# A change to a kernel

A Trainium2 kernel in Tile for eight cores. Each change is traced through the code before it is run; then its result is given, and at the end why.

## The inputs

From the reference program:

~~~python
kernel_name = 'mk_decoder_postln_d1_seqx_r8_268561'
~~~

The reference program's inputs, by name, type and shape, before any split over the cores:

~~~text
x: bfloat16 [16, 128, 256]
ctx_2048: bfloat16 [16, 128, 256]
L0_attn_Wq: bfloat16 [256, 256]
L0_attn_bq: bfloat16 [256]
L0_attn_Wk: bfloat16 [64, 256]
L0_attn_bk: bfloat16 [64]
L0_attn_Wv: bfloat16 [64, 256]
L0_attn_bv: bfloat16 [64]
L0_attn_Wo: bfloat16 [256, 256]
L0_attn_bo: bfloat16 [256]
L0_attn_q_gain: bfloat16 [16]
L0_xattn_time_decay: bfloat16 [256]
L0_xattn_time_first: bfloat16 [256]
L0_ffn_up_weight: bfloat16 [1024, 256]
L0_ffn_down_weight: bfloat16 [256, 1024]
L0_ffn_up_scale: bfloat16 [1024]
L0_ffn_down_scale: bfloat16 [256]
L0_ffn_output_scale: bfloat16 [1]
~~~

## The kernel

This version passes the check below.

~~~python
import numpy as np
import ml_dtypes
from concourse import mybir
from concourse.replica_groups import get_cc_xor_peer_info
BF = mybir.dt.bfloat16
F32 = mybir.dt.float32
ALU = mybir.AluOpType
ACTF = mybir.ActivationFunctionType
AX = mybir.AxisListType
BIG = -1.0e30
NEG = -1.0e38
BOUND_BITS = 0x41400000
def input_shard_spec():
    s = ("core_a", "core_b", "hbm")
    return {"x": (s, None, None), "ctx_2048": (s, None, None)}
def _consts():
    bf = ml_dtypes.bfloat16
    p = np.arange(128)
    inv = 1.0 / 10000.0 ** (np.arange(0, 16, 2, dtype=np.float32) / 16)
    fr = np.outer(p.astype(np.float32), inv).astype(np.float32)
    cos, sin = np.cos(fr), np.sin(fr)
    rope = np.zeros((128, 2, 20, 16), np.float32)
    rope[:, 0, :, :8] = cos[:, None]
    rope[:, 0, :, 8:] = cos[:, None]
    rope[:, 1, :, :8] = sin[:, None]
    rope[:, 1, :, 8:] = -sin[:, None]
    rope[:, :, 16:20] *= 4.0
    r = np.arange(64)
    im = np.zeros((128, 128), np.float32)
    im[:, 0:64] = (p[:, None] % 64) == r[None]
    im[:, 64:128] = np.where((p[:, None] % 64) > r[None], BIG, 0.0)
    sel = np.zeros((8, 12, 128), np.float32)
    for pp in range(2):
        for gp in range(2):
            sel[pp * 4 + 2 * gp, pp * 2 + gp, 0:64] = 1.0
            sel[pp * 4 + 2 * gp + 1, pp * 2 + gp, 64:128] = 1.0
        for g in range(4):
            sel[pp * 4 + g, 4 + pp * 4 + g, :] = 1.0
    cen = np.zeros((128, 2, 256), np.float32)
    for t in range(2):
        cen[p, t, t * 128 + p] = 1.0
    cen -= 1.0 / 256
    return {
        "cen": cen.reshape(128, 512).astype(bf),
        "im": im.astype(bf),
        "rope": rope.reshape(128, 640).astype(bf),
        "sel": sel.reshape(8, 1536).astype(bf),
    }
def kernel(tc, ins, outs):
    nc = tc.nc
    out = outs[0]
    cst = {k: nc.inline_tensor(v, name="c_" + k) for k, v in _consts().items()}
    V, S, G, T = nc.vector, nc.scalar, nc.gpsimd, nc.tensor
    ld, la, lg = nc.sync.dma_start, nc.scalar.dma_start, nc.gpsimd.dma_start
    inp = {k: v[:] for k, v in ins.items()}
    with tc.sbuf_pool(name="cp", bufs=1) as cp, tc.sbuf_pool(name="wk", bufs=2) as wk, \
            tc.psum_pool(name="ps", bufs=2) as ps, tc.manual_schedule():
        im = cp.tile([128, 128], BF, name="im")
        idt = cp.tile([128, 128], BF, name="idt")
        ident = idt[:]
        xt = cp.tile([128, 2, 256], BF, name="xt")
        ct = cp.tile([128, 2, 256], BF, name="ct")
        wq = cp.tile([128, 2, 256], BF, name="wq")
        wkv = cp.tile([128, 256], BF, name="wkv")
        wo = cp.tile([128, 2, 256], BF, name="wo")
        up = cp.tile([128, 8, 256], BF, name="up")
        dn = cp.tile([128, 2, 1024], BF, name="dn")
        rope = cp.tile([128, 2, 20, 16], BF, name="rope")
        sel = cp.tile([128, 12, 128], BF, name="sel")
        brow = cp.tile([128, 384], BF, name="brow")
        bcol = cp.tile([128, 2], BF, name="bcol")
        bot = cp.tile([128, 2, 128], BF, name="bot")
        rows = cp.tile([4, 128], BF, name="rows")
        gain = cp.tile([128, 16], BF, name="gain")
        usb = cp.tile([128, 1024], BF, name="usb")
        dsb = cp.tile([128, 256], BF, name="dsb")
        osb = cp.tile([128, 1], BF, name="osb")
        cen = cp.tile([128, 2, 256], BF, name="cen")
        chk = cp.tile([1, 272], BF, name="chk")
        big = cp.tile([1, 1], F32, name="big")
        tk = [cp.tile([128, 1088], BF, name=f"tk{b}") for b in range(2)]
        warm = cp.tile([128, 512], BF, name="warm")
        V.memset(warm[:], 0.0)
        V.memset(brow[:], 0.0)
        def spin(n, cols=512):
            pw = ps.tile([128, 512], F32, tag="sc", name="pw")
            for i in range(n):
                T.matmul(pw[:, 0:cols], lhsT=warm[:, 0:128], rhs=warm[:, 0:cols], start=True, stop=True)
        spin(4)
        lg(out=wkv[64:128, :], in_=inp["L0_attn_Wv"])
        G.memset(ident, 0.0)
        G.affine_select(out=ident, in_=ident, compare_op=ALU.not_equal, fill=1.0, base=0, pattern=[[-1, 128]],
                        channel_multiplier=1)
        ld(out=xt[:], in_=inp["x"].rearrange("b p d -> p b d"))
        la(out=wq[:], in_=inp["L0_attn_Wq"].rearrange("(t p) d -> p t d", p=128))
        ld(out=wkv[0:64, :], in_=inp["L0_attn_Wk"])
        la(out=chk[:, 16:272], in_=inp["L0_xattn_time_first"].unsqueeze(0))
        S.preload_act_table_set("natural_log_exp_and_others")
        lg(out=brow[0:1, 0:256], in_=inp["L0_attn_bq"].unsqueeze(0))
        lg(out=brow[0:1, 256:320], in_=inp["L0_attn_bk"].unsqueeze(0))
        lg(out=brow[0:1, 320:384], in_=inp["L0_attn_bv"].unsqueeze(0))
        ld(out=rope[:].rearrange("p a h d -> p (a h d)"), in_=cst["rope"][:])
        ld(out=gain[:], in_=inp["L0_attn_q_gain"].partition_broadcast(128))
        ld(out=im[:], in_=cst["im"][:])
        ld(out=up[:, 0:4], in_=inp["L0_ffn_up_weight"].rearrange("(t p) d -> p t d", p=128)[:, 0:4])
        ld(out=wo[:], in_=inp["L0_attn_Wo"].rearrange("(t p) d -> p t d", p=128))
        ld(out=cen[:].rearrange("p t d -> p (t d)"), in_=cst["cen"][:])
        ld(out=rows[0:2, :], in_=inp["L0_xattn_time_decay"].rearrange("(a p) -> a p", p=128))
        ld(out=rows[2:4, :], in_=inp["L0_xattn_time_first"].rearrange("(a p) -> a p", p=128))
        ld(out=bcol[:], in_=inp["L0_attn_bo"].rearrange("(t p) -> p t", p=128))
        ld(out=up[:, 4:8], in_=inp["L0_ffn_up_weight"].rearrange("(t p) d -> p t d", p=128)[:, 4:8])
        ld(out=usb[:], in_=inp["L0_ffn_up_scale"].partition_broadcast(128))
        ld(out=dn[:], in_=inp["L0_ffn_down_weight"].rearrange("(t p) d -> p t d", p=128))
        ld(out=ct[:], in_=inp["ctx_2048"].rearrange("b p d -> p b d"))
        ld(out=dsb[:], in_=inp["L0_ffn_down_scale"].partition_broadcast(128))
        ld(out=osb[:], in_=inp["L0_ffn_output_scale"].partition_broadcast(128))
        ones = cp.tile([128, 128], BF, name="ones")
        V.memset(ones[:], 1.0)
        eps = cp.tile([128, 2], F32, name="eps")
        V.memset(eps[:, 0:1], 16 * 1.1920929e-07)
        V.memset(eps[:, 1:2], 1e-5)
        nm = [cp.tile([128, 2, 128], BF, name=f"nm{b}") for b in range(2)]
        ka = [cp.tile([128, 4, 64], BF, name=f"ka{b}") for b in range(2)]
        kb = [cp.tile([128, 4, 128], BF, name=f"kb{b}") for b in range(2)]
        va = [cp.tile([128, 2, 2, 17], BF, name=f"va{b}") for b in range(2)]
        vb = [cp.tile([128, 4, 17], BF, name=f"vb{b}") for b in range(2)]
        for b in range(2):
            V.memset(tk[b][:, 512:1088], 0.0)
            V.memset(kb[b][64:128, :, 0:64], 0.0)
            V.memset(va[b][:], 0.0)
            V.memset(va[b][0:64, :, 0, 16:17], 1.0)
            V.memset(va[b][64:128, :, 1, 16:17], 1.0)
            V.memset(vb[b][:, :, 16:17], 1.0)
        every = [cp.tile([128, 8, 256], BF, name=f"every{b}") for b in range(2)]
        def clear(eng, h, a, n):
            eng.memset(every[h][:].bitcast(F32)[:, a:a + n, :], 0.0)
        clear(V, 0, 1, 5)
        xT = [cp.tile([128, 2, 192], BF, name=f"xT{b}") for b in range(2)]
        wT = cp.tile([128, 2, 384], BF, name="wT")
        for b in range(2):
            pt = ps.tile([128, 2, 128], BF, tag="tp", name="pt")
            for t in range(2):
                T.transpose(pt[:, t, :], xt[:, b, t * 128:(t + 1) * 128], ident)
            V.tensor_copy(out=xT[b][:, :, 64:192], in_=pt[:])
            V.tensor_copy(out=xT[b][:, :, 0:64], in_=pt[:, :, 0:64])
        for t in range(2):
            pt = ps.tile([128, 384], BF, tag=("sc", "st")[t], name="pt")
            for e in range(2):
                T.transpose(pt[:, e * 128:(e + 1) * 128], wq[:, e, t * 128:(t + 1) * 128], ident)
            T.transpose(pt[:, 256:384], wkv[:, t * 128:(t + 1) * 128], ident)
            (V.tensor_copy if t else S.copy)(out=wT[:, t, :], in_=pt[:])
        def spread_bo():
            G.tensor_copy(out=bot[:], in_=bcol[:].unsqueeze(2).to_broadcast([128, 2, 128]))
        def mask_rows(b):
            for c in range(2):
                G.tensor_copy(out=tk[b][:, c * 512:c * 512 + 512].rearrange("p (j x) -> p j x", x=128)[:, :, 64:128],
                              in_=im[:, c * 64:64 + c * 64].unsqueeze(1).to_broadcast([128, 4, 64]))
        wdec = cp.tile([128, 2, 130], F32, name="wdec")
        exq = [cp.tile([128, 2, 130], BF, name=f"exq{b}") for b in range(2)]
        evq = [cp.tile([128, 2, 130], BF, name=f"evq{b}") for b in range(2)]
        G.memset(wdec[:], 0.0)
        for b in range(2):
            G.memset(exq[b][:], 0.0)
            G.memset(evq[b][:], 0.0)
        V.tensor_copy(out=chk[:, 0:16], in_=gain[0:1, :])
        V.tensor_reduce(out=big[:], in_=chk[:], axis=AX.X, op=ALU.max, apply_absolute_value=True)
        for c, eng in enumerate((V, G)):
            eng.tensor_mul(out=rope[:, c, 0:16, :], in0=rope[:, c, 0:16, :],
                           in1=gain[:].unsqueeze(2).to_broadcast([128, 16, 16]))
        mask_rows(0)
        qkb = [cp.tile([128, 20, 16], BF, name=f"qkb{b}") for b in range(2)]
        pqs = []
        def project():
            pqs.clear()
            for b in range(2):
                pq = ps.tile([128, 320], F32, tag="acc", name="pq")
                T.matmul(pq[:], lhsT=xT[b][:, 0, 64:192], rhs=wT[:, 0, 0:320], start=True, stop=False)
                T.matmul(pq[:], lhsT=xT[b][:, 1, 64:192], rhs=wT[:, 1, 0:320], start=False, stop=False)
                T.matmul(pq[:], lhsT=ones[:], rhs=brow[:, 0:320], start=False, stop=True)
                pqs.append(pq)
        def project_v():
            pv = ps.tile([128, 2, 2, 64], F32, tag="st", name="pv")
            for b in range(2):
                for h, lo in enumerate((64, 0)):
                    for t in range(2):
                        T.matmul(pv[:, b, h, :], lhsT=xT[b][:, t, lo:lo + 128], rhs=wT[:, t, 320:384], start=(t == 0), stop=False)
                    T.matmul(pv[:, b, h, :], lhsT=ones[:], rhs=brow[:, 320:384], start=False, stop=True)
            pqs.append(pv)
        def head_norm(b):
            pq = pqs[b]
            sq = wk.tile([128, 320], F32, name="sq")
            ss = wk.tile([128, 20], F32, name="ss")
            rr = wk.tile([128, 20], F32, name="rr")
            t1 = wk.tile([128, 20, 16], BF, name="t1")
            t2 = wk.tile([128, 20, 16], BF, name="t2")
            S.activation(out=sq[:], in_=pq[:], func=ACTF.Square)
            yield
            S.copy(out=qkb[b][:].rearrange("p h d -> p (h d)"), in_=pq[:])
            yield
            G.tensor_mul(out=t2[:, :, 0:8], in0=qkb[b][:, :, 8:16], in1=rope[:, 1, :, 0:8])
            yield
            V.tensor_reduce(out=ss[:], in_=sq[:].rearrange("p (h d) -> p h d", d=16), axis=AX.X, op=ALU.add)
            yield
            V.tensor_mul(out=t1[:], in0=qkb[b][:], in1=rope[:, 0])
            yield
            (G if b else V).tensor_mul(out=t2[:, :, 8:16], in0=qkb[b][:, :, 0:8], in1=rope[:, 1, :, 8:16])
            yield
            S.activation(out=rr[:], in_=ss[:], func=ACTF.Ln, bias=eps[:, 0:1])
            yield
            S.activation(out=rr[:], in_=rr[:], func=ACTF.Exp, scale=-0.5)
            yield
            V.tensor_add(out=t1[:], in0=t1[:], in1=t2[:])
            yield
            for part in ("kq" if b else "qk"):
                if part == "k":
                    V.tensor_mul(
                        out=tk[b][:, 512:1088].rearrange("p (g x) -> p g x", x=144)[:, :, 0:16],
                        in0=t1[:, 16:20, :],
                        in1=rr[:, 16:20].unsqueeze(2).to_broadcast([128, 4, 16]))
                else:
                    V.tensor_mul(
                        out=tk[b][:, 0:512].rearrange("p (j x) -> p j x", j=4)[:, :, 0:64]
                            .rearrange("p j (g d) -> p g j d", g=4),
                        in0=t1[:, 0:16, :].rearrange("p (g j) d -> p g j d", g=4),
                        in1=rr[:, 0:16].rearrange("p (g j) -> p g j", g=4).unsqueeze(3).to_broadcast([128, 4, 4, 16]))
                yield
        def v_copy(b):
            pv = pqs[2]
            cpy = S.copy
            cpy(out=vb[b][:, :, 0:16], in_=pv[:, b, 0].rearrange("p (g d) -> p g d", d=16))
            for i in range(2):
                cpy(out=va[b][i * 64:(i + 1) * 64, :, i, 0:16],
                    in_=pv[i * 64:(i + 1) * 64, b, 1].rearrange("p (a i d) -> p a i d", i=2, d=16)[:, :, i, :])
        qT = [cp.tile([128, 2, 4, 64], BF, name=f"qT{b}") for b in range(2)]
        pks = {}
        def k_transpose(b):
            pk = ps.tile([128, 4, 128], BF, tag="tp", name="pk")
            for g in range(4):
                T.transpose(pk[:, g, :], tk[b][:, 512 + g * 128:640 + g * 128], ident)
            (V.tensor_copy if b else S.copy)(out=ka[b][:], in_=pk[:, :, 0:64])
            pks[b] = pk
        def k_spread():
            S.copy(out=kb[0][:, :, 64:128], in_=pks[0][:, :, 64:128])
            V.tensor_copy(out=kb[0][0:64, :, 0:64], in_=ka[0][0:64, :, :])
        def q_transpose(b):
            pj = ps.tile([128, 4, 128], BF, tag="tp", name="pj")
            for j in range(4):
                T.transpose(pj[:, j, :], tk[b][:, j * 128:(j + 1) * 128], ident)
            V.tensor_copy(out=qT[b][:].rearrange("p c j q -> p j c q"), in_=pj[:].rearrange("p j (c q) -> p j c q", c=2))
            if b:
                V.tensor_copy(out=kb[b][:, :, 64:128], in_=pks[b][:, :, 64:128])
                V.tensor_copy(out=kb[b][0:64, :, 0:64], in_=ka[b][0:64, :, :])
        def layernorm(src, dst, early):
            st = wk.tile([128, 6], F32, tag="st6", name="st")
            mv = wk.tile([128, 2], F32, tag="mv", name="mv")
            rs = wk.tile([128, 2], F32, tag="rs", name="rs")
            V.bn_stats(out=st[:], in_=src)
            V.bn_aggr(out=mv[:], in_=st[:])
            yield
            S.activation(out=rs[:, 0:1], in_=mv[:, 1:2], func=ACTF.Ln, bias=eps[:, 1:2])
            if early:
                off = wk.tile([128, 256], F32, tag="off", name="off")
                V.tensor_scalar_sub(out=off[:], in0=src, scalar1=mv[:, 0:1])
            yield
            S.activation(out=rs[:, 1:2], in_=rs[:, 0:1], func=ACTF.Exp, scale=-0.5)
            yield
            if early:
                V.tensor_scalar_mul(out=dst, in0=off[:], scalar1=rs[:, 1:2])
            else:
                V.tensor_scalar(out=dst, in0=src, scalar1=mv[:, 0:1], scalar2=rs[:, 1:2],
                                op0=ALU.subtract, op1=ALU.mult)
        x1 = [cp.tile([128, 256], BF, name=f"x1{b}") for b in range(2)]
        woT = cp.tile([128, 2, 256], BF, name="woT")
        def attention(b):
            pa_ = ps.tile([128, 2, 4, 64], F32, tag="sc", name="pa_")
            for p in range(2):
                T.matmul(pa_[:, p], lhsT=qT[b][:, 0, 2 * p:2 * p + 2, :], rhs=ka[b][:], start=True, stop=True)
            V.tensor_reduce(out=nm[b][:, 0, 0:8].rearrange("p (a g) -> p a g", a=2), in_=pa_[:], axis=AX.X,
                            op=ALU.max, negate=True)
            yield
            pb0 = ps.tile([128, 4, 128], F32, tag="sc", name="pb0")
            T.matmul(pb0[:], lhsT=qT[b][:, 1, 0:2, :], rhs=kb[b][:], start=True, stop=True)
            V.tensor_reduce(out=nm[b][:, 1, 0:4], in_=pb0[:], axis=AX.X, op=ALU.max, negate=True)
            yield
            for part in ("sc", "st"):
                if part == "st":
                    pst = ps.tile([128, 2, 4, 64], F32, tag="st", name="pst")
                    for gp in range(2):
                        T.matmul(pst[:, gp], lhsT=ka[b][:, 2 * gp:2 * gp + 2, :], rhs=qT[b][:, 0],
                                 start=(gp == 0), stop=False)
                else:
                    pb1 = ps.tile([128, 4, 128], F32, tag="sc", name="pb1")
                    T.matmul(pb1[:], lhsT=qT[b][:, 1, 2:4, :], rhs=kb[b][:], start=True, stop=True)
                    V.tensor_reduce(out=nm[b][:, 1, 4:8], in_=pb1[:], axis=AX.X, op=ALU.max, negate=True)
                yield
            pm = ps.tile([128, 128], BF, tag="tp", name="pm")
            mt0 = wk.tile([128, 128], BF, tag="mt0", name="mt0")
            T.transpose(pm[:], nm[b][:, 0, :], ident)
            S.copy(out=mt0[:], in_=pm[:])
            psb = [ps.tile([128, 2, 4, 64], F32, tag="st", name="psb0")]
            for i in range(2):
                T.matmul(psb[0][:, i], lhsT=kb[b][:, i, :], rhs=qT[b][:, 1], start=(i == 0), stop=False)
            for gp in range(2):
                for p in range(2):
                    T.matmul(pst[:, gp, 2 * p:2 * p + 2, :], lhsT=sel[:, p * 2 + gp, :], rhs=mt0[:],
                             start=False, stop=(gp == 1 and p == 1))
            pe = wk.tile([128, 2, 4, 64], BF, tag="pea", name="pe")
            S.activation(out=pe[:], in_=pst[:], func=ACTF.Exp)
            yield
            pm = ps.tile([128, 128], BF, tag="tp", name="pm")
            mt1 = wk.tile([128, 128], BF, tag="mt1", name="mt1")
            T.transpose(pm[:], nm[b][:, 1, :], ident)
            S.copy(out=mt1[:], in_=pm[:])
            yield
            pes = []
            for gp in range(2):
                if gp:
                    psb.append(ps.tile([128, 2, 4, 64], F32, tag="st", name="psb1"))
                    for i in range(2):
                        T.matmul(psb[gp][:, i], lhsT=kb[b][:, 2 * gp + i, :], rhs=qT[b][:, 1], start=(i == 0), stop=False)
                for i in range(2):
                    for p in range(2):
                        T.matmul(psb[gp][:, i, 2 * p:2 * p + 2, :], lhsT=sel[:, 4 + p * 4 + 2 * gp + i, :], rhs=mt1[:],
                                 start=False, stop=(i == 1 and p == 1))
                pb = wk.tile([128, 2, 4, 64], BF, tag=f"peb{gp}", name="pb")
                S.activation(out=pb[:], in_=psb[gp][:], func=ACTF.Exp)
                pes.append(pb)
                yield
            yield from finish_attention(b, pe, pes)
        def finish_attention(b, pe, pes):
            po = ps.tile([128, 2, 2, 4, 17], F32, tag="acc", name="po")
            for gp in range(2):
                for p in range(2):
                    T.matmul(po[:, 0, p, 2 * gp:2 * gp + 2, :], lhsT=pe[:, gp, 2 * p:2 * p + 2, :],
                             rhs=va[b][:, gp], start=True, stop=True)
            for gp in range(2):
                for i in range(2):
                    for p in range(2):
                        T.matmul(po[:, 1, p, 2 * gp + i, :], lhsT=pes[gp][:, i, 2 * p:2 * p + 2, :],
                                 rhs=vb[b][:, 2 * gp + i, :], start=True, stop=True)
            def residual():
                pa = ps.tile([128, 256], F32, tag=("acc", "sc")[b], name="pa")
                for t in range(2):
                    T.matmul(pa[:], lhsT=xT[b][:, t, 64:192], rhs=cen[:, t, :], start=(t == 0), stop=False)
                    T.matmul(pa[:], lhsT=bot[:, t, :], rhs=cen[:, t, :], start=False, stop=False)
                return pa
            yield
            pov = po[:].rearrange("q c p g d -> q (c p g) d")
            rec = wk.tile([128, 16], F32, name="rec")
            V.reciprocal(out=rec[:], in_=pov[:, :, 16])
            on = wk.tile([128, 2, 128], BF, name="on")
            V.tensor_mul(out=on[:].rearrange("q c (h d) -> q (c h) d", d=16), in0=pov[:, :, 0:16],
                         in1=rec[:].unsqueeze(2).to_broadcast([128, 16, 16]))
            pa = residual() if b else None
            yield
            pt = ps.tile([128, 2, 128], BF, tag="tp", name="pt")
            for c in range(2):
                T.transpose(pt[:, :, c * 64:(c + 1) * 64], on[:, c, :], ident)
            oT = wk.tile([128, 2, 128], BF, name="oT")
            V.tensor_copy(out=oT[:], in_=pt[:])
            yield
            pa = pa or residual()
            yield
            T.matmul(pa[:], lhsT=oT[:, 0, :], rhs=woT[:, 0, :], start=False, stop=False)
            T.matmul(pa[:], lhsT=oT[:, 1, :], rhs=woT[:, 1, :], start=False, stop=True)
            yield
            junk = wk.tile([128, 256], BF, tag="junk", name="junk")
            rs = wk.tile([128, 2], F32, tag="rsw", name="rs")
            S.activation(out=junk[:], in_=pa[:], func=ACTF.Square, accum_out=rs[:, 0:1])
            S.activation(out=rs[:, 1:2], in_=rs[:, 0:1], func=ACTF.Ln, scale=1.0 / 256, bias=eps[:, 1:2])
            yield
            S.activation(out=rs[:, 1:2], in_=rs[:, 1:2], func=ACTF.Exp, scale=-0.5)
            yield
            if b:
                S.activation(out=x1[b][:], in_=pa[:], func=ACTF.Identity, scale=rs[:, 1:2])
            else:
                V.tensor_scalar_mul(out=x1[b][:], in0=pa[:], scalar1=rs[:, 1:2])
            yield
        def bounded_attention(b):
            es = []
            for part in range(3):
                pst = ps.tile([128, 2, 4, 64], F32, tag=("sc", "sc", "st")[part], name="pst")
                for i in range(2):
                    if part == 0:
                        T.matmul(pst[:, i], lhsT=ka[b][:, 2 * i:2 * i + 2, :], rhs=qT[b][:, 0], start=True, stop=True)
                    else:
                        T.matmul(pst[:, i], lhsT=kb[b][:, 2 * part - 2 + i, :], rhs=qT[b][:, 1], start=True, stop=True)
                pe = wk.tile([128, 2, 4, 64], BF, tag=f"fpe{part}", name="pe")
                S.activation(out=pe[:], in_=pst[:], func=ACTF.Exp)
                es.append(pe)
                yield
            yield from finish_attention(b, es[0], es[1:])
        upT = cp.tile([128, 2, 8, 128], BF, name="upT")
        dnT = cp.tile([128, 8, 256], BF, name="dnT")
        dsc = cp.tile([128, 256], BF, name="dsc")
        def prep_up(pieces):
            for t, hh in pieces:
                pt = ps.tile([128, 4, 128], BF, tag="st", name="pt")
                for i in range(4):
                    T.transpose(pt[:, i, :], up[:, hh * 4 + i, t * 128:(t + 1) * 128], ident)
                yield
                sl = upT[:, t, hh * 4:hh * 4 + 4, :]
                S.activation(out=sl, in_=pt[:], func=ACTF.Sign)
                yield
                G.tensor_mul(out=sl, in0=sl, in1=usb[:, hh * 512:hh * 512 + 512].rearrange("p (a b) -> p a b", a=4))
                yield
        DN_ON_DVE = ((2, 0), (3, 1))
        def prep_dn():
            pts = []
            def turn(hh):
                pt = ps.tile([128, 2, 256], BF, tag="sc" if hh == 3 else "st", name="pt")
                for i in range(2):
                    for t in range(2):
                        h = hh * 2 + i
                        T.transpose(pt[:, i, t * 128:(t + 1) * 128], dn[:, t, h * 128:(h + 1) * 128], ident)
                pts.append(pt)
            def sign(hh, i, n):
                S.activation(out=dnT[:, hh * 2 + i:hh * 2 + i + n, :], in_=pts[hh][:, i:i + n, :], func=ACTF.Sign)
            def scale(hh, i=0, n=2):
                sl = dnT[:, hh * 2 + i:hh * 2 + i + n, :]
                (V if (hh, i) in DN_ON_DVE else G).tensor_mul(out=sl, in0=sl, in1=dsc[:].unsqueeze(1).to_broadcast([128, n, 256]))
            turn(0)
            yield
            sign(0, 0, 2)
            yield
            turn(1)
            yield
            scale(0)
            yield
            sign(1, 0, 1)
            yield
            turn(2)
            yield
            turn(3)
            yield
            sign(1, 1, 1)
            yield
            scale(1)
            yield
            sign(2, 0, 2)
            yield
            scale(2)
            yield
            for i in range(2):
                sign(3, i, 1)
                yield
                scale(3, i, 1)
                yield
        ctT2 = cp.tile([128, 2, 2, 128], BF, name="ctT2")
        ctT = [ctT2[:, b] for b in range(2)]
        cols = cp.tile([128, 4], F32, name="cols")
        edec = cp.tile([128, 2], F32, name="edec")
        ccp = cp.tile([128, 2], F32, name="ccp")
        ccn = cp.tile([128, 2], F32, name="ccn")
        wneg = cp.tile([128, 2, 128], F32, name="wneg")
        unr = cp.tile([128, 2], F32, name="unr")
        fdec = cp.tile([128, 2], F32, name="fdec")
        def prep_ct():
            pt = ps.tile([128, 2, 2, 128], BF, tag="sc", name="pt")
            for b in range(2):
                for t in range(2):
                    T.transpose(pt[:, b, t, :], ct[:, b, t * 128:(t + 1) * 128], ident)
            V.tensor_copy(out=ctT2[:], in_=pt[:])
        def scale_dn():
            G.tensor_mul(out=dsc[:], in0=dsb[:], in1=osb[:].to_broadcast([128, 256]))
        def prep_decay():
            pt = ps.tile([128, 4], BF, tag="tp", name="pt")
            T.transpose(pt[:], rows[:], ident[0:4, 0:4])
            S.copy(out=cols[:], in_=pt[:])
            S.activation(out=edec[:], in_=cols[:, 0:2], func=ACTF.Exp)
            G.tensor_sub(out=ccp[:], in0=edec[:], in1=cols[:, 2:4])
            G.tensor_sub(out=ccn[:], in0=cols[:, 2:4], in1=edec[:])
            for t in range(2):
                G.tensor_scalar(out=wneg[:, t, :], in0=wneg[:, t, :], scalar1=edec[:, t:t + 1], scalar2=-1.0,
                                op0=ALU.add, op1=ALU.mult)
                G.memset(wneg[:, t, 127:128], NEG)
        def bounded_decay():
            pt = ps.tile([128, 4], BF, tag="sc", name="pt")
            T.transpose(pt[:], rows[:], ident[0:4, 0:4])
            S.activation(out=edec[:], in_=pt[:, 0:2], func=ACTF.Exp)
            S.mul(out=unr[:], in_=pt[:, 2:4], mul=-1.0)
        def spread_decay():
            S.activation(out=fdec[:], in_=edec[:], func=ACTF.Exp, scale=-1.0)
            for t in range(2):
                G.tensor_scalar_add(out=wdec[:, t, 1:129], in0=wdec[:, t, 1:129], scalar1=fdec[:, t:t + 1])
        wop = cp.tile([128, 2, 2, 128], BF, name="wop")
        def permute_wo():
            for e in range(2):
                for a in range(2):
                    G.tensor_copy(out=wop[:, e, :, a * 64:a * 64 + 64].rearrange("p x (g d) -> p x g d", g=4),
                                  in_=wo[:, e, :].rearrange("p (g a x d) -> p a x g d", g=4, a=2, x=2)[:, a])
        def prep_wo():
            pt = ps.tile([128, 2, 256], F32, tag="acc", name="pt")
            for jj in range(2):
                for e in range(2):
                    T.matmul(pt[:, jj, :], lhsT=wop[:, e, jj, :], rhs=cen[:, e, :], start=(e == 0), stop=(e == 1))
            yield
            V.tensor_copy(out=woT[:], in_=pt[:])
            yield
        x2 = [cp.tile([128, 256], BF, name=f"x2{b}") for b in range(2)]
        z = [cp.tile([128, 257], F32, name=f"z{b}") for b in range(2)]
        ab = [cp.tile([128, 2, 258], BF, name=f"ab{b}") for b in range(2)]
        def shifted_setup():
            V.memset(sel[:], 0.0)
            lg(out=sel[0:8].rearrange("p a k -> p (a k)"), in_=cst["sel"][:])
            G.memset(wneg[:], 0.0)
            for b in range(2):
                V.memset(nm[b][:], 0.0)
                G.memset(z[b][:, 0:1], NEG)
                G.memset(ab[b][:, :, 0:2], 0.0)
        def wkv_layer(b):
            vT = ctT[b].rearrange("p t s -> p (t s)")
            pt = ps.tile([128, 256], BF, tag="tp", name="pt")
            for t in range(2):
                T.transpose(pt[:, t * 128:(t + 1) * 128], x1[b][:, t * 128:(t + 1) * 128], ident)
            V.tensor_tensor_scan(out=z[b][:, 1:257], data0=pt[:], data1=wneg[:].rearrange("p t s -> p (t s)"),
                                 initial=NEG, op0=ALU.max, op1=ALU.add)
            d1 = wk.tile([128, 256], F32, name="d1")
            V.tensor_sub(out=d1[:], in0=z[b][:, 0:256], in1=pt[:])
            yield
            m1 = wk.tile([128, 2, 256], F32, name="m1")
            m2 = wk.tile([128, 2, 256], F32, name="m2")
            V.tensor_scalar_min(out=m1[:, 0, :], in0=d1[:], scalar1=0.0)
            V.tensor_scalar(out=m1[:, 1, :], in0=d1[:], scalar1=0.0, scalar2=-1.0, op0=ALU.max, op1=ALU.mult)
            ex = wk.tile([128, 2, 256], BF, name="ex")
            ey = wk.tile([128, 2, 256], BF, name="ey")
            for t in range(2):
                sl = slice(t * 128, (t + 1) * 128)
                S.activation(out=m2[:, 0, sl], in_=d1[:, sl], func=ACTF.Relu, bias=ccn[:, t:t + 1], scale=-1.0)
            S.activation(out=ex[:], in_=m1[:], func=ACTF.Exp)
            yield
            for t in range(2):
                sl = slice(t * 128, (t + 1) * 128)
                S.activation(out=m2[:, 1, sl], in_=d1[:, sl], func=ACTF.Relu, bias=ccp[:, t:t + 1])
            S.activation(out=ey[:], in_=m2[:], func=ACTF.Exp, scale=-1.0)
            ev = wk.tile([128, 256], BF, name="ev")
            ew = wk.tile([128, 256], BF, name="ew")
            V.tensor_tensor_scan(out=ab[b][:, 0, 2:258], data0=ex[:, 0, :], data1=ex[:, 1, :], initial=0.0,
                                 op0=ALU.mult, op1=ALU.add)
            V.tensor_mul(out=ev[:], in0=ex[:, 1, :], in1=vT)
            V.tensor_tensor_scan(out=ab[b][:, 1, 2:258], data0=ex[:, 0, :], data1=ev[:], initial=0.0,
                                 op0=ALU.mult, op1=ALU.add)
            G.tensor_mul(out=ew[:], in0=ey[:, 1, :], in1=vT)
            yield
            nd = wk.tile([128, 2, 256], BF, name="nd")
            rc = wk.tile([128, 256], F32, name="rc")
            rb = wk.tile([128, 256], BF, name="rb")
            V.tensor_mul(out=nd[:, 0, :], in0=ab[b][:, 0, 1:257], in1=ey[:, 0, :])
            V.tensor_add(out=nd[:, 0, :], in0=nd[:, 0, :], in1=ey[:, 1, :])
            S.activation(out=rc[:], in_=nd[:, 0, :], func=ACTF.Ln)
            S.activation(out=rb[:], in_=rc[:], func=ACTF.Exp, scale=-1.0)
            V.tensor_mul(out=nd[:, 1, :], in0=ab[b][:, 1, 1:257], in1=ey[:, 0, :])
            V.tensor_add(out=nd[:, 1, :], in0=nd[:, 1, :], in1=ew[:])
            pa = ps.tile([128, 256], F32, tag="acc", name="pa")
            T.matmul(pa[:], lhsT=ident, rhs=x1[b][:], start=True, stop=False)
            yield
            y = wk.tile([128, 256], BF, name="y")
            V.tensor_mul(out=y[:], in0=nd[:, 1, :], in1=rb[:])
            for t in range(2):
                T.matmul(pa[:, t * 128:(t + 1) * 128], lhsT=y[:, t * 128:(t + 1) * 128], rhs=ident,
                         start=False, stop=(t == 1))
            yield
            yield from layernorm(pa[:], x2[b][:], False)
            yield
        st2 = [cp.tile([128, 2, 2, 130], BF, name=f"st2{b}") for b in range(2)]
        def bounded_wkv(b):
            pt = ps.tile([128, 2, 128], BF, tag="tp", name="pt")
            for t in range(2):
                T.transpose(pt[:, t, :], x1[b][:, t * 128:(t + 1) * 128], ident)
            ek = wk.tile([128, 2, 128], BF, tag="ek", name="ek")
            ev = wk.tile([128, 2, 128], BF, tag="evf", name="ev")
            for t in range(2):
                S.activation(out=exq[b][:, t, 1:129], in_=pt[:, t, :], func=ACTF.Exp, bias=unr[:, t:t + 1])
                if t == 0:
                    yield
            pa = ps.tile([128, 256], F32, tag="acc", name="pa")
            T.matmul(pa[:], lhsT=ident, rhs=x1[b][:], start=True, stop=False)
            if b:
                G.tensor_mul(out=evq[b][:, :, 1:129], in0=exq[b][:, :, 1:129], in1=ctT[b])
            yield
            S.activation(out=ek[:], in_=pt[:], func=ACTF.Exp)
            G.tensor_mul(out=ev[:], in0=ek[:], in1=ctT[b])
            yield
            flat = wdec[:].rearrange("p t s -> p (t s)")
            for t in range(2):
                V.tensor_tensor_scan(out=st2[b][:, 0, t], data0=wdec[:, t], data1=exq[b][:, t], initial=0.0,
                                     op0=ALU.mult, op1=ALU.add)
            yield
            if not b:
                V.tensor_mul(out=evq[b][:, :, 1:129], in0=exq[b][:, :, 1:129], in1=ctT[b])
            yield
            den = wk.tile([128, 2, 128], BF, tag="den", name="den")
            num = wk.tile([128, 2, 128], BF, tag="num", name="num")
            rc = wk.tile([128, 2, 128], F32, tag="frc", name="rc")
            rb = wk.tile([128, 2, 128], BF, tag="frb", name="rb")
            V.tensor_add(out=den[:], in0=st2[b][:, 0, :, 0:128], in1=ek[:])
            S.activation(out=rc[:], in_=den[:], func=ACTF.Ln)
            yield
            S.activation(out=rb[:], in_=rc[:], func=ACTF.Exp, scale=-1.0)
            yield
            V.tensor_tensor_scan(out=st2[b][:, 1].rearrange("p t s -> p (t s)"), data0=flat,
                                 data1=evq[b][:].rearrange("p t s -> p (t s)"), initial=0.0, op0=ALU.mult, op1=ALU.add)
            yield
            V.tensor_add(out=num[:], in0=st2[b][:, 1, :, 0:128], in1=ev[:])
            yield
            y = wk.tile([128, 2, 128], BF, tag="fy", name="y")
            V.tensor_mul(out=y[:], in0=num[:], in1=rb[:])
            yield
            for t in range(2):
                T.matmul(pa[:], lhsT=y[:, t, :], rhs=cen[:, t, :], start=False, stop=(t == 1))
            yield
            junk = wk.tile([128, 256], BF, tag="junk", name="junk")
            rs = wk.tile([128, 2], F32, tag="rsw", name="rs")
            S.activation(out=junk[:], in_=pa[:], func=ACTF.Square, accum_out=rs[:, 0:1])
            S.activation(out=rs[:, 1:2], in_=rs[:, 0:1], func=ACTF.Ln, scale=1.0 / 256, bias=eps[:, 1:2])
            yield
            S.activation(out=rs[:, 1:2], in_=rs[:, 1:2], func=ACTF.Exp, scale=-0.5)
            yield
            if b:
                V.tensor_scalar_mul(out=x2[b][:], in0=pa[:], scalar1=rs[:, 1:2])
            else:
                S.activation(out=x2[b][:], in_=pa[:], func=ACTF.Identity, scale=rs[:, 1:2])
            yield
        mine = [cp.tile([128, 256], BF, name=f"mine{b}") for b in range(2)]
        def ffn_layer(b):
            pt = ps.tile([128, 2, 128], BF, tag="tp", name="pt")
            for t in range(2):
                T.transpose(pt[:, t, :], x2[b][:, t * 128:(t + 1) * 128], ident)
            xT2 = wk.tile([128, 2, 128], BF, name="xT2")
            V.tensor_copy(out=xT2[:], in_=pt[:])
            pa = ps.tile([128, 256], F32, tag="acc", name="pa")
            T.matmul(pa[:], lhsT=ident, rhs=x2[b][:], start=True, stop=False)
            yield
            hd = wk.tile([128, 8, 128], BF, name="hd")
            for c in range(4):
                ph = ps.tile([128, 2, 128], F32, tag="tp" if c == 2 and not b else ("sc", "st")[c % 2], name="ph")
                for i in range(2):
                    h = c * 2 + i
                    T.matmul(ph[:, i, :], lhsT=upT[:, 0, h, :], rhs=xT2[:, 0, :], start=True, stop=False)
                    T.matmul(ph[:, i, :], lhsT=upT[:, 1, h, :], rhs=xT2[:, 1, :], start=False, stop=True)
                if c in ((0, 1), (1, 3))[b]:
                    V.tensor_scalar_max(out=hd[:, 2 * c:2 * c + 2, :], in0=ph[:], scalar1=0.0)
                else:
                    S.activation(out=hd[:, 2 * c:2 * c + 2, :], in_=ph[:], func=ACTF.Relu)
                yield
            for h in range(8):
                T.matmul(pa[:], lhsT=hd[:, h, :], rhs=dnT[:, h, :], start=False, stop=(h == 7))
                if h == 4:
                    yield
            yield
            yield from layernorm(pa[:], mine[b][:], b)
            yield
        def emit(order, gens, once):
            for name in order.split():
                if name in ("pu", "pd"):
                    for _ in range(3):
                        next(gens[name], None)
                elif name in ("Pu", "Pd"):
                    next(gens[name.lower()], None)
                elif name[0] == "s":
                    spin(int(name[1:]))
                elif name in once:
                    once.pop(name)()
                else:
                    next(gens[name], None)
            assert not once
        def rest(order, attn, wkv_, decay, spread):
            gens = {"pu": prep_up(((1, 0), (0, 1), (1, 1))), "pd": prep_dn(), "wo": prep_wo()}
            for b in range(2):
                gens.update({f"a{b}": attn(b), f"w{b}": wkv_(b), f"f{b}": ffn_layer(b)})
            emit(order, gens, {"k1": lambda: k_transpose(1), "q1": lambda: q_transpose(1), "dc": decay, "dd": spread, "ct": prep_ct,
                               "me": lambda: clear(G, 1, 6, 2), "xs": scale_dn})
            assert all(next(g, 0) == 0 for g in gens.values())
        flags = []
        def load_flag():
            flags.append(nc.values_load(big[:].bitcast(mybir.dt.int32), min_val=0, max_val=0x7fffffff))
        project()
        project_v()
        emit("""
            z1 hn0 hn0 hn1 vl hn0 hn0 hn0 hn0 hn0 hn0 z2 hn1 v0 v1 s2 Pu Pu hn0 hn1 hn0 hn0 hn1 hn1 hn1 m1 wp cb Pu q0 hn1 k0 hn1 hn1 kz hn1 hn1
        """, {"hn0": head_norm(0), "hn1": head_norm(1), "pu": prep_up(((0, 0),))},
            {"v0": lambda: v_copy(0), "v1": lambda: v_copy(1), "k0": lambda: k_transpose(0),
             "kz": k_spread, "q0": lambda: q_transpose(0), "wp": permute_wo, "m1": lambda: mask_rows(1), "cb": spread_bo, "vl": load_flag,
            "z1": lambda: clear(G, 0, 6, 2), "z2": lambda: clear(G, 1, 1, 5)})
        with tc.If(flags[0] < BOUND_BITS, preferred_fallthrough_block=True) as cmp:
            rest("""
                Pu a0 a0 a0 k1 q1 wo Pu dc a1 a0 wo a0 Pu dd a1 a1 ct Pu Pu a0 a0 a0 Pu xs a1 Pu Pd a0 a0 a1 Pu Pd a0 a1 Pu w0 a1 a1 w0 w0 s4 a1 a1 Pd w0 w0 w0 a1 w0 w0
                Pd me Pd w1 w1 w1 w0 w0 w0 w1 Pd Pd s4 w0 w0 w1 w1 w0 w1 w1 w1 w1 Pd Pd Pd f0 w1 Pd Pd f0 f0 Pd w1 w1 f0 Pd w1 Pd f0 f0 f1 f0 f1 f0 f1 f0 f1 f0 f1 f0 f1 f1 f1 f1 f1 f1
            """, bounded_attention, bounded_wkv, bounded_decay, spread_decay)
        with cmp.Else():
            shifted_setup()
            rest("""
                wo wo
pu pu pu k1 q1 me xs dc dd ct a0 a0 a0 a0 a0 a0 a0 a0 a0 a0 a0 a0 a0 a0 a0 a0 a0
                a0 a1 a1 a1 a1 a1 a1 a1 a1 a1 a1 a1 a1 a1 a1 a1 a1 a1 a1
                w0 w0 w0 w0 w0 w0 w0 w0 w0 w0 w0 pd pd pd pd pd pd pd w1 w1 w1 w1 w1 w1 w1 w1 w1 w1 w1
                f0 f0 f0 f0 f0 f0 f0 f0 f0 f0 f0 f0 f0 f1 f1 f1 f1 f1 f1 f1 f1 f1 f1 f1 f1 f1
            """, attention, wkv_layer, prep_decay, lambda: None)
        with tc.collective(replica_groups=[list(range(8))], shared_outs=[every[0][:], every[1][:]], sems=2) as cc_:
            cc_.wait_entry_barrier(synchronizes=[])
            for h in range(2):
                for arm in tc.SwitchCoreId([mybir.EngineType.Pool], n=128):
                    rank = arm.logical % 8
                    base = arm.logical - rank
                    if rank:
                        to = get_cc_xor_peer_info(arm.logical, rank, node_id_4=arm.node_id_4)
                        cc_.remote_dma(every[h][:, rank, :], mine[h][:], remote_sem=cc_.sems[h], pid=to.peer_pid,
                                       routing_id=to.peer_routing_id, dma_engine_mask=to.peer_dma_mask)
                    else:
                        total = sum(bin(get_cc_xor_peer_info(base + r, r, node_id_4=arm.node_id_4).peer_dma_mask).count("1")
                                    for r in range(1, 8))
                        cc_.wait_inc(cc_.sems[h], total, acquire=[every[h][:, 1:, :]])
        view = out[:].rearrange("(r b) p d -> b p r d", b=2)
        for h in range(2):
            nc.sync.dma_start(out=view[h, :, 0, :], in_=mine[h][:])
            nc.sync.dma_start(out=view[h, :, 1:5, :], in_=every[h][:, 1:5, :])
            nc.scalar.dma_start(out=view[h, :, 5:8, :], in_=every[h][:, 5:8, :])
~~~

## The check

Each version is built for the chip and then run in the instruction-level simulator with its race detector on. The run must end, and the outputs must be finite and agree with the reference within bounds. A version can fail by a data race, a semaphore race, a deadlock, NaN or inf, wrong values, a read of memory that it has not written, or a refusal by the build. The simulator fills memory that was never written with NaN and refuses most reads of bytes that still belong to an earlier tile. Tile gives a tile its slot at its first write; tiles of one tag take their slots in the order in which the code first writes them, while other ready work may be reordered; a deadlock over slots is found when the kernel is built. The race detector takes semaphore waits and drains, with what follows from them, as order. Queue order serves between TensorE's matmuls and transposes, except in the row-tile case below; on another engine it does not order a compute instruction's write after an earlier compute instruction's read, whatever the distance. It also counts as data races, when nothing orders them, two engines on one PSUM bank and 32-partition quadrant, reads included; two matmuls from different row tiles of one tiling mode into one bank and quadrant; and two Pool instructions in which different Q7 cores both read or both write the same 16 partitions, the cores being counted from each operand's start partition. A wait on an engine's compute instruction covers its earlier compute instructions. Most reads of SBUF or PSUM bytes last written under another tensor's name are refused, padding included.

## Change 1, to the kernel above

~~~diff
--- before.py
+++ after.py
@@ -257,14 +257,18 @@
             V.bn_stats(out=st[:], in_=src)
             V.bn_aggr(out=mv[:], in_=st[:])
             yield
-            S.activation(out=rs[:, 0:1], in_=mv[:, 1:2], func=ACTF.Ln, bias=eps[:, 1:2])
             if early:
+                G.tensor_scalar(out=rs[:, 1:2], in0=mv[:, 1:2], scalar1=1e-5, scalar2=-0.5, op0=ALU.add, op1=ALU.pow)
+            else:
+                S.activation(out=rs[:, 0:1], in_=mv[:, 1:2], func=ACTF.Ln, bias=eps[:, 1:2])
+            if 0:
                 off = wk.tile([128, 256], F32, tag="off", name="off")
                 V.tensor_scalar_sub(out=off[:], in0=src, scalar1=mv[:, 0:1])
             yield
-            S.activation(out=rs[:, 1:2], in_=rs[:, 0:1], func=ACTF.Exp, scale=-0.5)
-            yield
-            if early:
+            if not early:
+                S.activation(out=rs[:, 1:2], in_=rs[:, 0:1], func=ACTF.Exp, scale=-0.5)
+            yield
+            if 0:
                 V.tensor_scalar_mul(out=dst, in0=off[:], scalar1=rs[:, 1:2])
             else:
                 V.tensor_scalar(out=dst, in0=src, scalar1=mv[:, 0:1], scalar2=rs[:, 1:2],
~~~

### Trace

1. Diff, in order.
   - Hunk line 1: in `layernorm`, the `S.activation(... Ln ...)` into `rs[:, 0:1]` moves under `else`. With `early` true, `G.tensor_scalar` writes `rs[:, 1:2]` from `mv[:, 1:2]` with add 1e-5, then pow -0.5.
   - Line 2: the `off` tile (tag "off", pool `wk`) and its `V.tensor_scalar_sub` fall under `if 0:`.
   - Line 3: the Exp into `rs[:, 1:2]` runs only when `not early`; the `yield` stays outside.
   - Line 4: the final `V.tensor_scalar_mul` from `off` is dead; the fused `V.tensor_scalar` writes `dst` in both cases.

2. Who calls it with `early` true? `ffn_layer(b)` has `layernorm(pa[:], mine[b][:], b)`, so b=0 is false and b=1 true. `wkv_layer` passes `False`. Only `mine[1]` changes, in both arms of the `If`. For b=0 the sequence is bn_stats, bn_aggr, yield, Ln, yield, Exp, yield, tensor_scalar, exactly as before.

3. Do the generator steps still match the order strings? The old early path yields after bn_aggr, after Ln and sub, and after Exp: three. The new path yields after bn_aggr, after the Pool op, and after the skipped Exp: three. `ffn_layer` adds the same yields around it, so `assert all(next(g, 0) == 0 ...)` sees the same counts. One f1 step now emits nothing, which is harmless in `emit`.

4. Is the Pool instruction legal? Input `mv[:, 1:2]` is a [128,1] F32 SBUF tile from `wk`; output `rs[:, 1:2]` is [128,1] F32 in SBUF. No PSUM operand appears, so the rule in the Trainium skill's "PSUM — Partial Sum Buffer" that Pool cannot touch PSUM is kept; `pa` is read only by VectorE. Both scalars are immediates. The unchanged code has `G.tensor_scalar` with two ops in `prep_decay`, but with add and mult. Whether `ALU.pow` is accepted on Pool is not shown by a printed line, and the Trainium skill does not say. This remains the residual risk for a build refusal.

5. Is every byte read after a write? `rs[:, 0:1]` is not written for b=1. Its old reader was the Exp, now skipped. The final op reads `scalar1=mv[:, 0:1]`, written by `V.bn_aggr`, and `scalar2=rs[:, 1:2]`, written by Pool. The unwritten column has no reader, so no NaN read arises. `mv` is filled whole by bn_aggr.

6. Is the chain VectorE to Pool to VectorE ordered? All three touch tiles, and `manual_schedule` keeps program order while the framework still derives semaphores from the tile accesses. bn_aggr writes `mv`, Pool reads it (RAW across engines, wait), Pool writes `rs`, VectorE reads it (wait). Nothing here lies in a critical section. Pool against Pool: cores are counted from start partition 0, and each core reads and writes its own 16 partitions, so different cores do not meet. The neighbours on Pool before it are, in the bounded arm, the `scale` multiplies on `dnT` and, in the Else arm, the `ew` multiply of `wkv_layer(1)`; after it comes the collective; none touches `mv` or `rs`.

7. Slots of tag "rs", bufs=2: in the bounded arm the first tile is f0's, the second is f1's. The final VectorE op of f0 reads slot 0 while Pool writes slot 1. In the Else arm `wkv_layer` takes two earlier ones. f0's tile reuses w0's slot and f1's reuses w1's; the writer changes from ScalarE to Pool, and the release depends on all accessors of the earlier tile. The last access to each earlier tile is still written before the first write of the tile that takes its slot, so no slot cycle forms. Dropping "off" only frees space.

8. Is the fused VectorE op legal on PSUM `pa`? One tensor input in PSUM, two F32 pointer scalars of equal dtype in SBUF, BF output in SBUF. Start quadrants are all 0. `pa` is tag "acc", whose f1 bank now sees bn_stats and the tensor_scalar, both on VectorE, after the last matmul with `stop=(h == 7)`. No second engine reads the bank, so no collision is introduced.

9. Values: old rs = exp(-0.5·ln(var+1e-5)); `eps[:, 1:2]` is 1e-5. New rs = (var+1e-5)^-0.5. These are equal. var is non-negative, so the base is at least about 1e-5 and the result at most about 316: finite. (src−mean)·rs in one op equals the two-step form with F32 inside. `mine[1]` stays bf16 and is fully written before `remote_dma`, whose read is tracked as before.

10. Weighing: no race, slot cycle, unread byte or changed value was found. The riskiest new access is the Pool write of `rs[:, 1:2]` followed by VectorE's `scalar2=rs[:, 1:2]`; it is closed by both naming the same tile `rs`, which gives a cross-engine wait. The only open doubt is pow on Pool at the build. The forecast is a pass.

Verdict before the run: it passes the check (chance of passing: 84 in 100).

### Result

The version was refused by the build.

~~~text
AssertionError: tensor_scalar on nc.gpsimd: op0=add and op1=pow must each be one of bypass, add, subtract, mult, max, min, is_equal, is_gt, is_ge, is_le, is_lt, the Pool engine's TENSOR_SCALAR op set (neuron-cc: NCC_IXCG966 "Instruction engine check failed (Pool)"; a bit-vector op pair is a Vector-engine-only form there, NCC_IBIR766). not_equal and the bit-vector ops run on nc.vector.tensor_scalar; divide, pow, mod and abs_max on neither engine's tensor_scalar
~~~

## Why change 1 failed

Another version passed the same check. Against the failing version:

~~~diff
--- before.py
+++ after.py
@@ -123,9 +123,11 @@
         ka = [cp.tile([128, 4, 64], BF, name=f"ka{b}") for b in range(2)]
         kb = [cp.tile([128, 4, 128], BF, name=f"kb{b}") for b in range(2)]
         va = [cp.tile([128, 2, 2, 17], BF, name=f"va{b}") for b in range(2)]
+        half = cp.tile([128, 1], F32, name="half")
         vb = [cp.tile([128, 4, 17], BF, name=f"vb{b}") for b in range(2)]
         for b in range(2):
             V.memset(tk[b][:, 512:1088], 0.0)
+            V.memset(half[:], -0.5)
             V.memset(kb[b][64:128, :, 0:64], 0.0)
             V.memset(va[b][:], 0.0)
             V.memset(va[b][0:64, :, 0, 16:17], 1.0)
@@ -258,7 +260,7 @@
             V.bn_aggr(out=mv[:], in_=st[:])
             yield
             if early:
-                G.tensor_scalar(out=rs[:, 1:2], in0=mv[:, 1:2], scalar1=1e-5, scalar2=-0.5, op0=ALU.add, op1=ALU.pow)
+                G.tensor_scalar_add(out=rs[:, 0:1], in0=mv[:, 1:2], scalar1=1e-5); G.tensor_tensor(out=rs[:, 1:2], in0=rs[:, 0:1], in1=half[:], op=ALU.pow)
             else:
                 S.activation(out=rs[:, 0:1], in_=mv[:, 1:2], func=ACTF.Ln, bias=eps[:, 1:2])
             if 0:
~~~

The build stopped at the line that change 1 adds to `layernorm`: `G.tensor_scalar(out=rs[:, 1:2], in0=mv[:, 1:2], scalar1=1e-5, scalar2=-0.5, op0=ALU.add, op1=ALU.pow)`. The rule that decides is in the message. On `nc.gpsimd`, both ops of `tensor_scalar` must come from bypass, add, subtract, mult, max, min and five comparisons. `op0=ALU.add` is in that set and `op1=ALU.pow` is not. The message adds that pow is allowed on neither engine's `tensor_scalar`, so a move to VectorE would be refused as well.

The line is reached because `ffn_layer` calls `layernorm(pa[:], mine[b][:], b)`, and `early` is true for b=1.

The repair splits the instruction. `G.tensor_scalar_add` writes mv+1e-5 into `rs[:, 0:1]`. Then `G.tensor_tensor(... in1=half[:], op=ALU.pow)` raises it to the exponent held in `half`, a [128, 1] F32 tile that `V.memset(half[:], -0.5)` fills. Add is in the permitted set, and pow reaches Pool through an instruction that this rule does not cover. The arithmetic stays (var+1e-5)^-0.5, so this cures the refusal rather than silencing it. The version with it passed.

On a chip. The build refuses this version, so no program exists and nothing reaches a chip.

The trace in hindsight. Step 4 reached the right place: "Whether `ALU.pow` is accepted on Pool is not shown by a printed line". Step 10 then treated this as a small doubt and forecast a pass. Operands, memory and shapes were checked, and the op pair was left open although it decided the case. The printed kernel gave a hint, not proof: its only two-op `G.tensor_scalar` uses `ALU.add` and `ALU.mult`, `ALU.pow` occurs nowhere, and every inverse square root of a variance or mean square goes through Ln and Exp on ScalarE. The exact op set appears only in the message.

Step 6 says the `scale` multiplies on `dnT` stand before the new Pool instruction; the bounded order string bears that out, since no Pd follows the first f1. Step 7's "no slot cycle forms" and step 9's values were not run for this version; the passing version keeps the tiles of `layernorm`, adds only `half`, and computes the same formula in two instructions.

To carry over. When a change puts a new ALU op into `tensor_scalar` on Pool, check the op against that instruction's own op set on that engine, apart from operand legality. By the message, pow is outside it on Pool and on VectorE alike.
